# A change to a kernel

A Trainium2 kernel in Tile. Each change is traced through the code before it is run; then its result is given, and at the end why.

## The inputs

From the reference program:

~~~python
kernel_name = 'mk_adaln_ffn_d1_seqx_r4_7b7b92'
~~~

The reference program's inputs, by name, type and shape:

~~~text
x: float32 [8, 256, 1024]
itok_B_3_7: int32 [8]
L0_cond_weight: float32 [8, 1024, 1024]
L0_ffn_base_W: float32 [1024, 1024]
L0_ffn_base_b: float32 [1024]
L0_ffn_router_W: float32 [15, 1024]
L0_ffn_router_b: float32 [15]
L0_ffn_A: float32 [8, 16, 1024]
L0_ffn_B: float32 [8, 1024, 16]
L0_ffn_expert_map: int32 [15]
~~~

## The kernel

This version passes the check below.

~~~python
from contextlib import ExitStack
import concourse.bass as bass
import concourse.tile as tile
from concourse import mybir
from concourse._compat import with_exitstack
from concourse.bass import ds, ts
from concourse.masks import make_identity
F32 = mybir.dt.float32
I32 = mybir.dt.int32
AF = mybir.ActivationFunctionType
ALU = mybir.AluOpType
AX = mybir.AxisListType
SCALING = 32.0 / 16.0
@with_exitstack
def kernel_body(
    ctx: ExitStack,
    tc: tile.TileContext,
    xq: bass.AP,
    xr: bass.AP,
    ids: bass.AP,
    wq: bass.AP,
    bq: bass.AP,
    base_b: bass.AP,
    ar: bass.AP,
    router_b: bass.AP,
    bT: bass.AP,
    emap: bass.AP,
    outq: bass.AP,
):
    nc = tc.nc
    P = 128
    B = ids.shape[1]
    S = 256
    KC = 8
    KH = 4
    OH = 512
    NA = wq.shape[0]
    N = emap.shape[1]
    ER = bT.shape[0]
    E = (N + 1) // 2
    R = ER // E
    GB = 4
    NTT = S // P
    assert ER == P and E == 8 and B % GB == 0
    const = ctx.enter_context(tc.tile_pool(name="const", bufs=1))
    ypool = ctx.enter_context(tc.tile_pool(name="y", bufs=1))
    wpool = ctx.enter_context(tc.tile_pool(name="w", bufs=8))
    dram = ctx.enter_context(
        tc.tile_pool(name="scratch", bufs=1, space=bass.MemoryType.DRAM)
    )
    NS = 4
    left_raw = dram.tile([7, P, NS, 4 * P], F32, name="left_raw")
    left_sum = dram.tile([7, P, NS, 3 * P], F32, name="left_sum")
    ids_sb = const.tile([1, B], I32, name="ids_sb")
    nc.sync.dma_start(ids_sb, ids)
    rb = const.tile([P, N], F32, name="rb")
    nc.scalar.dma_start(rb, router_b.to_broadcast([P, N]))
    em_i = const.tile([P, N], I32, name="em_i")
    nc.scalar.dma_start(em_i, emap.to_broadcast([P, N]))
    bb = const.tile([P, KC], F32, name="bb")
    nc.scalar.dma_start(bb, base_b)
    ys = [
        ypool.tile([P, 2, 2, 2, 2, 2, S], F32, name=f"y{g}") for g in range(B // GB)
    ]
    hwTs = [const.tile([P, 2, 2, S], F32, name=f"hwT{g}") for g in range(B // GB)]
    up = const.tile([P, 3, 2, S], F32, name="up")
    upd = const.tile([P, 3, S], F32, name="upd")
    def project(b, ar_sb, rpool, ps_h, order=(0, 1)):
        y = ys[b // GB]
        th, bi = b % GB // 2, b % 2
        h = rpool.tile([P, NTT, ER], F32, name="h")
        lg = rpool.tile([P, NTT, N], F32, name="lg")
        ph = ps_h.tile([P, NTT, ER + N], F32, name="ph")
        for j in order:
            for k in range(KC):
                nc.tensor.matmul(
                    ph[:, j],
                    lhsT=y[:, k // KH, th, k % KH // 2, bi, k % 2, ts(j, P)],
                    rhs=ar_sb[:, k, :],
                    start=(j == order[0] and k == 0),
                    stop=(k == KC - 1),
                    skip_group_check=True,
                )
        nc.scalar.copy(h, ph[:, :, :ER])
        nc.vector.tensor_add(
            lg, ph[:, :, ER:], rb.unsqueeze(1).to_broadcast([P, NTT, N])
        )
        mx = rpool.tile([P, NTT], F32, name="mx")
        nc.vector.tensor_reduce(mx, lg, AX.X, ALU.max)
        nc.vector.tensor_sub(lg, lg, mx.unsqueeze(2).to_broadcast([P, NTT, N]))
        ex = rpool.tile([P, NTT, N], F32, name="ex")
        nc.scalar.activation(ex, lg, AF.Exp)
        return h, ex
    def weigh(h, ex, route, rpool):
        den = rpool.tile([P, NTT], F32, name="den")
        nc.vector.tensor_reduce(den, ex, AX.X, ALU.add)
        rden = rpool.tile([P, NTT], F32, name="rden")
        nc.vector.reciprocal(rden, den)
        pr = rpool.tile([P, NTT, N], F32, name="pr")
        nc.vector.tensor_mul(pr, ex, rden.unsqueeze(2).to_broadcast([P, NTT, N]))
        top = rpool.tile([P, NTT, 8], F32, name="top")
        rest = rpool.tile([P, NTT, N], F32, name="rest")
        for j in range(NTT):
            nc.vector.max(out=top[:, j, :], in_=pr[:, j, :])
        for j in range(NTT):
            nc.vector.match_replace(
                out=rest[:, j, :],
                in_to_replace=top[:, j, :],
                in_values=pr[:, j, :],
                imm_value=0.0,
            )
        kept = rpool.tile([P, NTT, N], F32, name="kept")
        nc.vector.tensor_sub(kept, pr, rest)
        w = rpool.tile([P, NTT, E], F32, name="w")
        for j in range(NTT):
            kr = rpool.tile([P, E, N], F32, name="kr")
            nc.vector.tensor_mul(
                kr, route, kept[:, j, :].unsqueeze(1).to_broadcast([P, E, N])
            )
            nc.vector.tensor_reduce(w[:, j, :], kr, AX.X, ALU.add)
        hw = rpool.tile([P, NTT, ER], F32, name="hw")
        nc.vector.tensor_mul(
            hw.rearrange("p j (e r) -> p (j e) r", r=R),
            h.rearrange("p j (e r) -> p (j e) r", r=R),
            w.rearrange("p j e -> p (j e)").unsqueeze(2).to_broadcast([P, NTT * E, R]),
        )
        return hw
    def turn(b, hw, ident, ps_t):
        pt = ps_t.tile([P, S], F32, name="pt")
        for j in range(NTT):
            nc.tensor.transpose(pt[:, ts(j, P)], hw[:, j, :], ident)
        nc.scalar.copy(hwTs[b // GB][:, b % GB // 2, b % 2, :], pt)
    with ExitStack() as phase:
        cpool = phase.enter_context(tc.tile_pool(name="c1", bufs=1))
        xpool = phase.enter_context(tc.tile_pool(name="x", bufs=2))
        tpool = phase.enter_context(tc.tile_pool(name="t", bufs=2))
        rpool = phase.enter_context(tc.tile_pool(name="route", bufs=2))
        mpool = phase.enter_context(tc.tile_pool(name="m", bufs=1))
        prep = phase.enter_context(tc.tile_pool(name="prep", bufs=1))
        ps = phase.enter_context(
            tc.tile_pool(name="ps", bufs=2, space=bass.MemoryType.PSUM)
        )
        ps_h = phase.enter_context(
            tc.tile_pool(name="ps_h", bufs=1, space=bass.MemoryType.PSUM)
        )
        ps_t = phase.enter_context(
            tc.tile_pool(name="ps_t", bufs=1, space=bass.MemoryType.PSUM)
        )
        ident = cpool.tile([P, P], F32, name="ident")
        make_identity(nc, ident)
        em_f = cpool.tile([P, N], F32, name="em_f")
        nc.vector.tensor_copy(em_f, em_i)
        route = cpool.tile([P, E, N], F32, name="route")
        for e in range(E):
            nc.vector.tensor_scalar(
                route[:, e, :], em_f, float(e), SCALING, ALU.is_equal, ALU.mult
            )
        ar_sb = cpool.tile([P, KC, ER + N], F32, name="ar_sb")
        def block(acc, left, right, first, k_outer=False):
            order = [(m, k) for m in range(KH) for k in range(KH)]
            if k_outer:
                order.sort(key=lambda mk: mk[1])
            for n, (m, k) in enumerate(order):
                nc.tensor.matmul(
                    acc[:, m // 2, m % 2, :],
                    lhsT=left[:, k, ts(m, P)],
                    rhs=right[:, k, :],
                    start=(first and n == 0),
                    stop=(k == KH - 1),
                    skip_group_check=True,
                )
        spare = prep.tile([P, 28, P], F32, name="spare")
        def prepare_load(n):
            blocks = 12 if n < NS else 16
            nc.sync.dma_start(
                spare[:, :blocks].rearrange("p q o -> p (q o)"),
                bq[n % NS, :, : blocks * P],
            )
        def prepare(n):
            add, sub = nc.vector.tensor_add, nc.vector.tensor_sub
            ls = 3 if n < NS else 4
            raw = spare[:, : 4 * ls].rearrange("p (l q) o -> p l q o", l=ls)
            summed = spare[:, 4 * ls : 7 * ls].rearrange("p (l q) o -> p l q o", l=ls)
            if ls == 4:
                add(raw[:, 2], raw[:, 3], raw[:, 2])
                sub(raw[:, 3], raw[:, 0], raw[:, 3])
                sub(raw[:, 0], raw[:, 2], raw[:, 0])
                sub(raw[:, 1], raw[:, 1], raw[:, 0])
            add(summed[:, :, 0], raw[:, :, 2], raw[:, :, 3])
            sub(summed[:, :, 1], summed[:, :, 0], raw[:, :, 0])
            sub(raw[:, :, 2], raw[:, :, 0], raw[:, :, 2])
            sub(summed[:, :, 2], raw[:, :, 1], summed[:, :, 1])
            lo = 3 if ls == 4 else 0
            for t, u in ((left_raw, raw), (left_sum, summed)):
                nc.sync.dma_start(
                    t[lo : lo + ls, :, n % NS].rearrange("l p f -> p l f"),
                    u.rearrange("p l q o -> p l (q o)"),
                )
        def load(b):
            x = xpool.tile([P, 2, 2, KH, P], F32, name="x")
            q = {}
            def load_x(i, j):
                nc.sync.dma_start(
                    x[:, i, j].rearrange("p k t -> p (k t)"),
                    xq[b, :, ts(2 * i + j, KH * P)],
                )
            def load_w(name, i, parts=1):
                q[name] = wpool.tile([P, KH, OH], F32, name="wt")
                t, w = q[name].rearrange("p k o -> p (k o)"), KH * OH // parts
                for n in range(parts):
                    nc.sync.dma_start(
                        t[:, ts(n, w)],
                        wq[ds(adapter, 1), i, :, ts(n, w)].rearrange("e p f -> p (e f)"),
                    )
            if b == 0:
                load_x(0, 0)
            else:
                nc.sync.dma_start(x.rearrange("p i j k t -> p (i j k t)"), xq[b])
            adapter = nc.sync.value_load(ids_sb[0:1, b : b + 1], min_val=0, max_val=NA - 1)
            if b == 0:
                load_w("a11", 0, 4)
                load_x(1, 0)
                load_w("a12", 1, 4)
                load_x(0, 1)
                load_x(1, 1)
            else:
                load_w("a11", 0)
                load_w("a12", 1)
            load_w("a22", 3)
            load_w("a21", 2)
            return x, q
        def turns(x):
            b11, b12, b21, b22 = x[:, 0, 0], x[:, 0, 1], x[:, 1, 0], x[:, 1, 1]
            t1 = tpool.tile([P, KH, P], F32, name="t1")
            nc.vector.tensor_sub(t1, b12, b11)
            t2 = tpool.tile([P, KH, P], F32, name="t2")
            nc.vector.tensor_sub(t2, b22, t1)
            t4 = tpool.tile([P, KH, P], F32, name="t4")
            nc.vector.tensor_sub(t4, b21, t2)
            nc.vector.tensor_sub(b12, b22, b12)
            return t1, t2, t4
        def first_sum(q):
            q["s1"] = wpool.tile([P, KH, OH], F32, name="wt")
            nc.vector.tensor_add(q["s1"], q["a21"], q["a22"])
        def other_sums(q):
            q["s2"] = wpool.tile([P, KH, OH], F32, name="wt")
            nc.vector.tensor_sub(q["s2"], q["s1"], q["a11"])
            if q is first:
                q["s4"] = wpool.tile([P, KH, OH], F32, name="wt")
                nc.vector.tensor_sub(q["s4"], q["a12"], q["s2"])
                nc.vector.tensor_sub(q["a21"], q["a11"], q["a21"])
            else:
                nc.vector.tensor_sub(q["a21"], q["a11"], q["a21"])
                q["s4"] = wpool.tile([P, KH, OH], F32, name="wt")
                nc.vector.tensor_sub(q["s4"], q["a12"], q["s2"])
        EN = mybir.EngineType
        phase.enter_context(
            tc.manual_schedule(engines={EN.PE, EN.DVE, EN.Activation, EN.SP})
        )
        x, q = load(0)
        first = q
        nc.sync.dma_start(ar_sb.rearrange("p k n -> p (k n)"), ar)
        t1, t2, t4 = turns(x)
        first_sum(q)
        other_sums(q)
        waiting = None
        for b in range(B):
            last = b == B - 1
            def out(oh, th):
                return ys[b // GB][:, oh, b % GB // 2, :, b % 2, :, ts(th, P)]
            b11, b12, b21, b22 = x[:, 0, 0], x[:, 0, 1], x[:, 1, 0], x[:, 1, 1]
            if not last:
                x, nq = load(b + 1)
            if b > 0:
                prepare(b - 1)
            prepare_load(b)
            if b == 1:
                nc.sync.dma_start(up[:, :2].rearrange("p h q o -> p (h q o)"), bT)
            pa = ps.tile([P, 2, 2, P], F32, name="pa")
            pb = ps.tile([P, 2, 2, P], F32, name="pb")
            pc = ps.tile([P, 2, 2, P], F32, name="pc")
            m1 = mpool.tile([P, 2, 2, P], F32, name="m1")
            u2 = mpool.tile([P, 2, 2, P], F32, name="u2")
            m5 = mpool.tile([P, 2, 2, P], F32, name="m5")
            block(pa, q["a11"], b11, True, b == 0)
            nc.scalar.copy(m1, pa)
            if waiting:
                turn(*waiting, ident, ps_t)
            block(pb, q["a12"], b21, True, b == 0)
            nc.vector.tensor_add(out(0, 0), pb, m1)
            if b == 0:
                pd = ps.tile([P, 2, 2, P], F32, name="pb")
                block(pd, q["a22"], t4, True)
                nc.scalar.copy(out(1, 0), pd)
            if not last:
                nt1, nt2, nt4 = turns(x)
            block(pc, q["s1"], t1, True)
            nc.scalar.copy(m5, pc)
            block(pa, q["s2"], t2, False)
            nc.scalar.copy(u2, pa)
            if b > 0:
                h, ex = project(b - 1, ar_sb, rpool, ps_h)
            if not last:
                first_sum(nq)
            if b == 0:
                block(pc, q["s4"], b22, False)
                block(pa, q["a21"], b12, False)
                nc.vector.tensor_add(out(1, 1), pa, m5)
                nc.vector.tensor_add(out(1, 0), pa, out(1, 0))
            else:
                block(pa, q["a21"], b12, False)
                nc.vector.tensor_add(out(1, 1), pa, m5)
                hw = weigh(h, ex, route, rpool)
                waiting = b - 1, hw
                block(pc, q["s4"], b22, False)
                if last:
                    nc.vector.tensor_add(out(0, 1), pc, u2)
                    prepare(b)
                block(pa, q["a22"], t4, False)
                nc.scalar.copy(out(1, 0), pa)
            if not last:
                other_sums(nq)
                q, t1, t2, t4 = nq, nt1, nt2, nt4
                nc.vector.tensor_add(out(0, 1), pc, u2)
            if b == 1:
                nc.vector.tensor_sub(up[:, 2], up[:, 0], up[:, 1])
                nc.vector.tensor_sub(upd, up[:, :, 0], up[:, :, 1])
        turn(*waiting, ident, ps_t)
        h, ex = project(B - 1, ar_sb, rpool, ps_h, (1, 0))
        turn(B - 1, weigh(h, ex, route, rpool), ident, ps_t)
    with ExitStack() as phase:
        tpool = phase.enter_context(tc.tile_pool(name="t2", bufs=1))
        lpool = phase.enter_context(tc.tile_pool(name="l2", bufs=8))
        mpool = phase.enter_context(tc.tile_pool(name="m2", bufs=1))
        qpool = phase.enter_context(tc.tile_pool(name="q2", bufs=6))
        xpool = phase.enter_context(tc.tile_pool(name="x2", bufs=3))
        ps = phase.enter_context(
            tc.tile_pool(name="ps", bufs=2, space=bass.MemoryType.PSUM)
        )
        def block(acc, left, right, first, up=None, hw=None):
            for mi in range(2):
                for k in range(2):
                    nc.tensor.matmul(
                        acc[:, mi, :],
                        lhsT=left[:, 2 * k + mi, :],
                        rhs=right[:, k, :],
                        start=(first and mi == 0 and k == 0),
                        stop=(up is None and k == 1),
                        skip_group_check=True,
                    )
                if up is not None:
                    nc.tensor.matmul(
                        acc[:, mi, :],
                        lhsT=up[:, ts(mi, P)],
                        rhs=hw,
                        start=False,
                        stop=True,
                        skip_group_check=True,
                    )
        def product(left, right, base, into, u=None, hw=None):
            ra = wpool.tile([P, NS, 4 * P], F32, name="wt")
            nc.sync.dma_start(
                ra.rearrange("p s f -> p (s f)"), left_raw[left].rearrange("p s f -> p (s f)")
            )
            su = wpool.tile([P, NS, 3 * P], F32, name="wt")
            nc.sync.dma_start(
                su.rearrange("p s f -> p (s f)"), left_sum[left].rearrange("p s f -> p (s f)")
            )
            a11, a12, s3, a22 = (ra[:, :, ts(n, P)] for n in range(4))
            s1, s2, s4 = (su[:, :, ts(n, P)] for n in range(3))
            b11, b12, b21, b22 = right[:, 0, 0], right[:, 0, 1], right[:, 1, 0], right[:, 1, 1]
            def minus(x, y):
                t = lpool.tile([P, 2, S], F32, name="lt")
                nc.vector.tensor_sub(t, x, y)
                return t
            t1 = minus(b12, b11)
            t2 = minus(b22, t1)
            t3 = minus(b22, b12)
            t4 = minus(b21, t2)
            def take(dst, acc, i, j):
                if base is None:
                    nc.scalar.copy(dst, acc)
                else:
                    nc.vector.tensor_add(dst, acc, base(i, j))
            def term(i, j):
                if u is None:
                    return ()
                if (i, j) == (0, 1):
                    return upd[:, u, :], hw[:, 1, :]
                return up[:, u, i, :], hw[:, j, :]
            pa = ps.tile([P, 2, S], F32, name="pa")
            pb = ps.tile([P, 2, S], F32, name="pb")
            pc = ps.tile([P, 2, S], F32, name="pc")
            c11, c12, c21, c22 = into(0, 0), into(0, 1), into(1, 0), into(1, 1)
            block(pa, a11, b11, True)
            take(c11, pa, 0, 0)
            block(pc, s1, t1, True, *term(1, 1))
            take(c22, pc, 1, 1)
            block(pa, s2, t2, False)
            take(c12, pa, 0, 1)
            block(pb, a12, b21, True, *term(0, 0))
            nc.vector.tensor_add(c11, pb, c11)
            yield 0, 0, c11
            block(pa, s3, t3, False)
            nc.vector.tensor_add(c22, pa, c22)
            yield 1, 1, c22
            block(pc, s4, b22, False, *term(0, 1))
            nc.vector.tensor_add(c12, pc, c12)
            yield 0, 1, c12
            block(pa, a22, t4, False, *term(1, 0))
            take(c21, pa, 1, 0)
            yield 1, 0, c21
        def fresh(i, j):
            return qpool.tile([P, 2, S], F32, name="q")
        for g in range(B // GB):
            y, hw = ys[g], hwTs[g]
            def finish(oh, th, i, j, q):
                n = ((g * 2 + oh) * 2 + th) * 4 + 2 * i + j
                xt = xpool.tile([P, 2, S], F32, name="xt")
                nc.sync.dma_start(xt.rearrange("p m t -> p (m t)"), xr[n])
                for mi in range(2):
                    c = oh * KH + 2 * i + mi
                    nc.vector.scalar_tensor_tensor(
                        q[:, mi], xt[:, mi], bb[:, c : c + 1], q[:, mi], ALU.add, ALU.add
                    )
                nc.sync.dma_start(outq[n], q.rearrange("p m t -> p (m t)"))
            def flat(t):
                return t.rearrange("p i j k o -> p (i j k o)")
            b11, b12, b21, b22 = y[:, 0, 0], y[:, 0, 1], y[:, 1, 0], y[:, 1, 1]
            u = mpool.tile([P, 2, 2, 2, S], F32, name="u")
            v = mpool.tile([P, 2, 2, 2, S], F32, name="v")
            def at(t):
                return lambda i, j: t[:, i, j]
            for _ in product(0, b11, None, at(u)):
                pass
            for r in product(1, b21, at(u), fresh, 0, hw[:, 0]):
                finish(0, 0, *r)
            nc.vector.tensor_sub(flat(b11), flat(b12), flat(b11))
            t2 = tpool.tile([P, 2, 2, 2, S], F32, name="t2")
            nc.vector.tensor_sub(flat(t2), flat(b22), flat(b11))
            for _ in product(3, t2, at(u), at(u)):
                pass
            for _ in product(5, b11, at(u), at(v), 1, hw[:, 1]):
                pass
            for r in product(4, b22, at(v), fresh, 2, hw[:, 1]):
                finish(0, 1, *r)
            nc.vector.tensor_sub(flat(b12), flat(b22), flat(b12))
            for i, j, q in product(6, b12, None, fresh):
                nc.vector.tensor_add(u[:, i, j], u[:, i, j], q)
                nc.vector.tensor_add(q, v[:, i, j], q)
                finish(1, 1, i, j, q)
            nc.vector.tensor_sub(flat(b21), flat(b21), flat(t2))
            for r in product(2, b21, at(u), fresh, 1, hw[:, 0]):
                finish(1, 0, *r)
def kernel(**inputs):
    import numpy as _np
    import concourse.bacc as _bacc
    import concourse.tile as _tile
    from concourse import mybir as _mybir
    from concourse.bass_utils import run_bass_kernel_spmd as _run
    a = {name: _np.asarray(v) for name, v in inputs.items()}
    x = a["x"]
    nb, ns, d = x.shape
    down = a["L0_ffn_A"].reshape(-1, d)
    up = a["L0_ffn_B"].transpose(0, 2, 1).reshape(-1, d)
    both = _np.concatenate([down, a["L0_ffn_router_W"]], axis=0).T
    def quarters(w):
        w = w.reshape(-1, 2, d // 2, 2, d // 256, 128).transpose(0, 1, 3, 5, 4, 2)
        return w.reshape(-1, 4, 128, d // 256 * (d // 2))
    base = a["L0_ffn_base_W"].reshape(2, 2, 2, 128, 2, 2, 2, 128)
    base = base.transpose(6, 2, 7, 0, 4, 1, 5, 3).reshape(4, 128, 4, -1)
    base = base[:, :, [0, 1, 3, 2]]
    laid = {
        "xq": x.reshape(nb, 2, 128, 2, d // 256, 128)
        .transpose(0, 5, 3, 1, 4, 2)
        .reshape(nb, 128, -1),
        "xr": x.reshape(nb // 4, 2, 2, ns, 2, 2, 2, 128)
        .transpose(0, 4, 1, 5, 2, 7, 6, 3)
        .reshape(nb // 4 * 16, 128, -1),
        "ids": a["itok_B_3_7"].reshape(1, nb),
        "wq": quarters(a["L0_cond_weight"]),
        "bq": base.reshape(4, 128, -1),
        "base_b": a["L0_ffn_base_b"].reshape(d // 128, 128).T,
        "ar": both.reshape(d // 128, 128, -1).transpose(1, 0, 2).reshape(128, -1),
        "router_b": a["L0_ffn_router_b"].reshape(1, -1),
        "bT": up,
        "emap": a["L0_ffn_expert_map"].reshape(1, -1),
    }
    nc = _bacc.Bacc("TRN2", target_bir_lowering=False, num_devices=1)
    arrays, args = {}, []
    for name, v in laid.items():
        v = _np.ascontiguousarray(v)
        arrays[f"in_{name}_dram"] = v
        args.append(
            nc.dram_tensor(
                f"in_{name}_dram", v.shape, _mybir.dt.from_np(v.dtype), kind="ExternalInput"
            ).ap()
        )
    shape = laid["xr"].shape
    args.append(nc.dram_tensor("out_0_dram", shape, F32, kind="ExternalOutput").ap())
    with _tile.TileContext(nc) as tc:
        kernel_body(tc, *args)
    r = _run(nc, [arrays], core_ids=[0])
    got = r.results[0]["out_0_dram"]
    got = got.reshape(nb // 4, 2, 2, 2, 2, 128, 2, ns).transpose(0, 2, 4, 7, 1, 3, 6, 5)
    return _np.ascontiguousarray(got).reshape(nb, ns, d)
~~~

## The check

Each version is built for the chip and then run in the instruction-level simulator with its race detector on. The run must end, and the outputs must be finite and agree with the reference within bounds. A version can fail by a data race, a semaphore race, a deadlock, NaN or inf, wrong values, a read of memory that it has not written, or a refusal by the build. The simulator fills memory that was never written with NaN and refuses most reads of bytes that still belong to an earlier tile. Tile gives a tile its slot at its first write; tiles of one tag take their slots in the order in which the code first writes them, while other ready work may be reordered; a deadlock over slots is found when the kernel is built.

## Change 1, to the kernel above

~~~diff
--- before.py
+++ after.py
@@ -337,11 +337,14 @@
         ps = phase.enter_context(
             tc.tile_pool(name="ps", bufs=2, space=bass.MemoryType.PSUM)
         )
+        ps_e = phase.enter_context(
+            tc.tile_pool(name="ps_e", bufs=1, space=bass.MemoryType.PSUM)
+        )
         def block(acc, left, right, first, up=None, hw=None):
             for mi in range(2):
                 for k in range(2):
                     nc.tensor.matmul(
-                        acc[:, mi, :],
+                        acc[mi][:, mi, :],
                         lhsT=left[:, 2 * k + mi, :],
                         rhs=right[:, k, :],
                         start=(first and mi == 0 and k == 0),
@@ -350,14 +353,14 @@
                     )
                 if up is not None:
                     nc.tensor.matmul(
-                        acc[:, mi, :],
+                        acc[mi][:, mi, :],
                         lhsT=up[:, ts(mi, P)],
                         rhs=hw,
                         start=False,
                         stop=True,
                         skip_group_check=True,
                     )
-        def product(left, right, base, into, u=None, hw=None):
+        def product(left, right, base, into, u=None, hw=None, split=False):
             ra = wpool.tile([P, NS, 4 * P], F32, name="wt")
             nc.sync.dma_start(
                 ra.rearrange("p s f -> p (s f)"), left_raw[left].rearrange("p s f -> p (s f)")
@@ -377,20 +380,28 @@
             t2 = minus(b22, t1)
             t3 = minus(b22, b12)
             t4 = minus(b21, t2)
+            def add(dst, acc, other):
+                if acc[0] is acc[1]:
+                    nc.vector.tensor_add(dst, acc[0], other)
+                else:
+                    for mi in range(2):
+                        nc.vector.tensor_add(dst[:, mi], acc[mi][:, mi], other[:, mi])
             def take(dst, acc, i, j):
                 if base is None:
-                    nc.scalar.copy(dst, acc)
+                    nc.scalar.copy(dst, acc[0])
                 else:
-                    nc.vector.tensor_add(dst, acc, base(i, j))
+                    add(dst, acc, base(i, j))
             def term(i, j):
                 if u is None:
                     return ()
                 if (i, j) == (0, 1):
                     return upd[:, u, :], hw[:, 1, :]
                 return up[:, u, i, :], hw[:, j, :]
-            pa = ps.tile([P, 2, S], F32, name="pa")
-            pb = ps.tile([P, 2, S], F32, name="pb")
-            pc = ps.tile([P, 2, S], F32, name="pc")
+            pa = 2 * [ps.tile([P, 2, S], F32, name="pa")]
+            pb = 2 * [ps.tile([P, 2, S], F32, name="pb")]
+            pc = 2 * [ps.tile([P, 2, S], F32, name="pc")]
+            if split:
+                pa[1] = ps_e.tile([P, 2, S], F32, name="pe")
             c11, c12, c21, c22 = into(0, 0), into(0, 1), into(1, 0), into(1, 1)
             block(pa, a11, b11, True)
             take(c11, pa, 0, 0)
@@ -399,13 +410,13 @@
             block(pa, s2, t2, False)
             take(c12, pa, 0, 1)
             block(pb, a12, b21, True, *term(0, 0))
-            nc.vector.tensor_add(c11, pb, c11)
+            add(c11, pb, c11)
             yield 0, 0, c11
             block(pa, s3, t3, False)
-            nc.vector.tensor_add(c22, pa, c22)
+            add(c22, pa, c22)
             yield 1, 1, c22
             block(pc, s4, b22, False, *term(0, 1))
-            nc.vector.tensor_add(c12, pc, c12)
+            add(c12, pc, c12)
             yield 0, 1, c12
             block(pa, a22, t4, False, *term(1, 0))
             take(c21, pa, 1, 0)
@@ -414,8 +425,10 @@
             return qpool.tile([P, 2, S], F32, name="q")
         for g in range(B // GB):
             y, hw = ys[g], hwTs[g]
-            def finish(oh, th, i, j, q):
-                n = ((g * 2 + oh) * 2 + th) * 4 + 2 * i + j
+            def number(oh, th, i, j):
+                return ((g * 2 + oh) * 2 + th) * 4 + 2 * i + j
+            def residual(oh, th, i, j, q):
+                n = number(oh, th, i, j)
                 xt = xpool.tile([P, 2, S], F32, name="xt")
                 nc.sync.dma_start(xt.rearrange("p m t -> p (m t)"), xr[n])
                 for mi in range(2):
@@ -423,7 +436,12 @@
                     nc.vector.scalar_tensor_tensor(
                         q[:, mi], xt[:, mi], bb[:, c : c + 1], q[:, mi], ALU.add, ALU.add
                     )
+            def store(oh, th, i, j, q):
+                n = number(oh, th, i, j)
                 nc.sync.dma_start(outq[n], q.rearrange("p m t -> p (m t)"))
+            def finish(*r):
+                residual(*r)
+                store(*r)
             def flat(t):
                 return t.rearrange("p i j k o -> p (i j k o)")
             b11, b12, b21, b22 = y[:, 0, 0], y[:, 0, 1], y[:, 1, 0], y[:, 1, 1]
@@ -450,8 +468,15 @@
                 nc.vector.tensor_add(q, v[:, i, j], q)
                 finish(1, 1, i, j, q)
             nc.vector.tensor_sub(flat(b21), flat(b21), flat(t2))
-            for r in product(2, b21, at(u), fresh, 1, hw[:, 0]):
-                finish(1, 0, *r)
+            end = g == B // GB - 1
+            if end:
+                residual(1, 0, 1, 0, u[:, 1, 0])
+            for i, j, q in product(2, b21, at(u), fresh, 1, hw[:, 0], end):
+                if end and (i, j) == (1, 0):
+                    for mi in range(2):
+                        nc.sync.dma_start(outq[number(1, 0, 1, 0), :, ts(mi, S)], q[:, mi])
+                else:
+                    finish(1, 0, i, j, q)
 def kernel(**inputs):
     import numpy as _np
     import concourse.bacc as _bacc
~~~

### Trace

1. The hunks, in order.
 - New pool `ps_e`, bufs=1, PSUM, in the second phase.
 - `block` writes `acc[mi][:, mi, :]`, in both the main matmuls and the `up` matmul. The `start` expression is unchanged.
 - `product` gains `split`.
 - New helper `add` splits by mi when the two accumulators differ; `take` and three evacuations go through it.
 - `pa`, `pb`, `pc` become two-entry lists; with `split`, `pa[1]` is tile `pe`.
 - `finish` is divided into `residual` and `store`, with `number`.
 - For the last g, the residual of quarter (1,0) is folded into `u[:, 1, 0]` before `product(2, ...)`, and that quarter is stored in two DMAs.

2. PSUM space. Tags pa, pb and pc are [P, 2, 256] fp32, 2048 bytes each, so one bank each. Two buffers each make 6 banks, and `pe` makes 7 of 8. The first phase's PSUM pools close with its ExitStack. This fits, and each matmul output is 256 columns inside one bank.

3. Non-split calls. `2 * [ps.tile(...)]` repeats one object, so `acc[0] is acc[1]` is true and `acc[mi][:, mi, :]` is the old address. `add` issues the old single VectorE instruction. `take` with base None copies `acc[0]`, which is the whole tile. Products 0, 1, 3, 5, 4 and 6 are unchanged, and product 2 of every g but the last has `split` False.

4. The residual fold. `residual(1, 0, 1, 0, u[:, 1, 0])` gives n = ((g*2+1)*2+0)*4+2, and c = 4+2+mi, that is 6 and 7, as the old `finish` gave. Does another quarter also read `u[:, 1, 0]` in product 2? The base calls are `base(0,0)`, `base(1,1)`, `base(0,1)` and `base(1,0)`, once each, and only the last touches it. Product 6 has already finished `u[:, i, j]` for all four quarters, since its generator was drained. The later reads of `u[:, 1, 0]` are the two halves of `take(c21, pa, 1, 0)`. The residual is added exactly once, because the (1,0) branch skips `finish`.

5. The final DMAs. `outq[n]` has 512 columns; `ts(mi, S)` takes 0..255 and 256..511. `q[:, mi]` is [P, 256], and both halves of q were written by `add`. The last `yield` comes after both adds. Shapes match and every element is stored once.

6. New VectorE operands. `tensor_add(dst[:, mi], acc[mi][:, mi], other[:, mi])` has one PSUM input, with the other input and the output in SBUF, all starting at partition 0. That is legal. `pa[0]` columns 256..511 and `pe` columns 0..255 are never written in the split product; does anything read them? `add` reads `acc[0][:, 0]` and `acc[1][:, 1]` only, and the whole-tile copy in `take` needs base None, while here base is `at(u)`. No unwritten column is evacuated.

7. Bank sharing between engines. `pe` is its own tile and bank, and the tracker orders accesses by bank within a tensor. TensorE writing `pe` while VectorE reads `pa[0]` touches different banks. Four blocks use the pair in order: a11, s2, s3, a22; each half's read and following write are dependencies on that tile. No unordered pair appears.

8. Accumulation flags in the split product, with `start=(first and mi == 0 and k == 0)`.
 - `block(pa, a11, b11, True)`, mi=0, k=0: start True, into `pa[0]` columns 0..255. It clears that bank.
 - mi=0, k=1: start False, adds in `pa[0]`.
 - mi=1, k=0: start False, into `acc[1][:, 1, :]`, which is `pe` columns 256..511.
 - mi=1, k=1: start False, same place.
 - Later blocks on `pa` pass first=False, so start is False throughout.
 No matmul on `pe` ever carries start. In the unsplit form the mi=0 start cleared the whole bank, so the mi=1 half found clear bits. The Trainium skill's PSUM page says a start matmul clears only the bank of its own output, so clearing `pa[0]` does nothing for `pe`.

9. What bits does `pe`'s bank hold? `pe` has its first use at the last g, and no earlier second-phase tile uses `ps_e`. The first phase had ps in 6 banks, then ps_h, then ps_t. If pools stack in opening order, `ps_e` opens after a 6-bank `ps`, where `ps_h` stood. The placement rule is not printed, but the counts are the same, 6 banks ahead of it.

10. The last writer there is `project(B - 1, ..., (1, 0))`. Its `ph` is [P, 2, ER+N] with ER=128; E=8 forces N to 15 or 16, so 286 or 288 columns. Its first matmul clears the bank, then bits are set on columns 0..285 or 0..287. `pe` uses 256..511. Columns 256..285 or so overlap with bits set, holding the j=1 tail of `ph`: the last 15 or so h columns and all of the logits. Columns beyond have clear bits and are overwritten correctly.

11. Consequence. For mi=1 in `block(pa, a11, b11, True)`, about 30 token columns on all 128 partitions become product plus stale `ph`. The chain continues in the same bank, so the error enters `take(c11)`, `take(c12)`, `add(c22)` and `take(c21)`, that is, all four quarters. The stale values are finite projections and logits of real inputs, so no NaN follows from them.

12. Might the stale accumulate be refused as a read of another tile's bytes? The passing code already issues start=False onto columns first touched by a new tile (mi=1 of every first block), with bits clear, so output bytes are not checked wholesale. Whether a set bit triggers a refusal is not shown; the written-bits rule by itself yields finite wrong sums. Had `pe` been placed on ps_t's bank, `pt` covers only columns 0..255 and the result might survive, but the pool order points to ps_h's bank.

13. Weighing. Addresses, residual folding, DMAs and space all close. The open fault is the missing bank clear on `pe`: the start belongs to mi=0 only, while mi=1 now lives in a separate bank left with set bits by `ph`. The forecast is wrong values in the last group's (oh=1, th=0) quarters, with a stale-read refusal as the less likely form.

Verdict before the run: it gives wrong values (chance of passing: 10 in 100).

### Result

The version read memory that it had not written, or went out of bounds.

~~~text
RuntimeError: Attempt to read data for psum tensor pe_2858 (id: 84) accessed memory that's potentially conflicting with
  - ph_1853 (line 73, id: 40)
~~~

## Trying a fix

Steps 8 to 10 found this fault. The message's `pe_2858` is the tile of `ps_e`, and `ph_1853` is the tile of `project`, whose written bits survive in that bank. The first `mi == 1` matmul must carry `start` whenever its accumulator is a separate tile.

~~~diff
--- before.py
+++ after.py
@@ -348,5 +348,5 @@
                         lhsT=left[:, 2 * k + mi, :],
                         rhs=right[:, k, :],
-                        start=(first and mi == 0 and k == 0),
+                        start=(first and k == 0 and (mi == 0 or acc[1] is not acc[0])),
                         stop=(up is None and k == 1),
                         skip_group_check=True,
~~~

The first matmul into `pe` now clears its bank and overwrites, so no `ph` bit remains for the later sums. Unsplit accumulators keep their single start, and `pa[0]` sits in another bank, so its sums stay. PSUM stays at 7 banks. The remaining risk is a second fault in the residual fold or the halved stores, which the refusal would have hidden; both close when recounted. Chance of passing: 93 in 100.

The patched version passed the check.

The pass confirms that the missing `start` on `pe` caused the refusal, and that the residual fold and the halved stores hold no second fault that the check finds; the patched version was not run on a chip. The patch cures the fault: the first matmul into `pe` now overwrites. It gives up nothing of the change and adds no wait. Each shared accumulator keeps its single start.

## Why change 1 failed

The Trainium skill's PSUM page gives the deciding rule: a matmul with start clears written-bits over the bank of its own output, on the 32-partition quadrants that it writes, and a matmul without it adds wherever a bit is set. Before the change both halves of `pa` shared one bank, so the mi=0 start also cleared the columns of the mi=1 half. On a chip, the failing version would silently add the stale values (not run).

The trace in hindsight. Steps 8 to 10 hold. The wrong turn is step 12, carried into step 13: "the written-bits rule by itself yields finite wrong sums". It left the refusal as the less likely form.

The check as stated "refuses most reads of bytes that still belong to an earlier tile", and an add must read its destination. Step 12's observation about the passing code covers only clear bits, where the matmul overwrites and reads nothing. Step 10 had already shown set bits over `ph`'s data. Joined, these make a refusal the form to expect before any output can be compared, likely at the mi=1, k=0 matmul into `pe`.

Step 11's finite sums describe what a chip would do (not run), not what the simulator meets first.

To carry over. When a change moves part of an accumulation to its own PSUM tile, check that the first matmul into that bank carries start. If not, see whose written-bits remain there: adding onto them where the bytes still belong to the earlier tile is a read of that tile, which this simulator refuses before values are compared.
